# A change to a kernel

A Trainium2 kernel in raw Bass for eight cores. Each change is traced through the code before it is run; then its result is given, and at the end why.

## The inputs

From the reference program:

~~~python
kernel_name = 'mk_early_fusion_embed_d1_tok_img768_r4_5ec75c'
~~~

The reference program's inputs, by name, type and shape, before any split over the cores:

~~~text
x: float32 [32, 3, 96, 96]
x_txt: int32 [32, 128]
mask_BS_i1_0: int32 [32, 128]
L0_tok_gamma: float32 [3840]
L0_tok_beta: float32 [3840]
L0_tok_W: float32 [3840, 192]
L0_tok_b: float32 [192]
L0_txt_emb_word: float32 [8000, 192]
L0_txt_emb_pos: float32 [1024, 192]
L0_txt_emb_ln_s: float32 [192]
L0_txt_emb_ln_b: float32 [192]
L0_txt_Wq: float32 [4, 192, 192]
L0_txt_bq: float32 [4, 192]
L0_txt_Wk: float32 [4, 192, 192]
L0_txt_bk: float32 [4, 192]
L0_txt_Wv: float32 [4, 192, 192]
L0_txt_bv: float32 [4, 192]
L0_txt_Wo: float32 [4, 192, 192]
L0_txt_bo: float32 [4, 192]
L0_txt_ln1_s: float32 [4, 192]
L0_txt_ln1_b: float32 [4, 192]
L0_txt_W1: float32 [4, 192, 768]
L0_txt_b1: float32 [4, 768]
L0_txt_W2: float32 [4, 768, 192]
L0_txt_b2: float32 [4, 192]
L0_txt_ln2_s: float32 [4, 192]
L0_txt_ln2_b: float32 [4, 192]
L0_attn_Wi: float32 [192, 384]
L0_attn_bi: float32 [384]
L0_attn_Wconv: float32 [192, 4]
L0_attn_bconv: float32 [192]
L0_attn_Wdt: float32 [192, 192]
L0_attn_bdt: float32 [192]
L0_attn_WB: float32 [192, 3072]
L0_attn_bB: float32 [3072]
L0_attn_WC: float32 [192, 3072]
L0_attn_bC: float32 [3072]
L0_attn_A_log: float32 [192, 16]
L0_attn_D: float32 [192]
L0_attn_Wo: float32 [192, 192]
L0_attn_bo: float32 [192]
L0_ffn_slot_params: float32 [192, 8, 4]
L0_ffn_scale: float32 []
L0_ffn_W_down: float32 [8, 192, 24]
L0_ffn_b_down: float32 [8, 24]
L0_ffn_W_up: float32 [8, 24, 192]
L0_ffn_b_up: float32 [8, 192]
~~~

## The kernel

This version passes the check below. Parts that the changes do not touch are left out, as marked.

~~~python
from contextlib import ExitStack
import numpy as np
import concourse.bass as bass
from concourse import mybir
ALU = mybir.AluOpType
ACT = mybir.ActivationFunctionType
AX = mybir.AxisListType
F32 = mybir.dt.float32
BF16 = mybir.dt.bfloat16
F16 = mybir.dt.float16
I32 = mybir.dt.int32
P = 128
# ... lines 13 to 17 left out
S = 128
# ... lines 19 to 21 left out
NH = 12
DH = D // NH
# ... lines 24 to 29 left out
MASKED = -2.0 ** 50
# ... lines 31 to 34 left out
Q_SCALE = DH ** -0.5 / W_SCALE
SLOTS = 32
# ... lines 37 to 40 left out
ROW_GROUP = (1, 3, 0, 2)
# ... lines 42 to 134 left out
class SsmWeights:
# ... lines 136 to 144 left out
    def stage_buffers(self, sb):
        self.stage = sb("stage", [P, self.N_BUF, 3, self.COLUMNS])
        self.high = sb("high", [P, self.N_BUF, self.COLUMNS], F16)
    def piece(self, i):
        name, w = (("wB", self.wB), ("wC", self.wC))[i // (self.N_PIECES // 2)]
        c = i % (self.N_PIECES // 2) * self.COLUMNS
        return name, w, slice(c, c + self.COLUMNS)
    def load(self, sp, i):
        name, _, at = self.piece(i)
        w, st = self.io[name][:, at], self.stage[:, i % self.N_BUF]
# ... lines 155 to 161 left out
    def make_high(self, act, i):
        _, w, at = self.piece(i)
        self.wait_loaded(act, i)
        self.nc.scalar.mul(w[:, 0, at], self.stage[:, i % self.N_BUF, 0], W_SCALE)
        self.nc.scalar.mul(w[:, 2, at], self.stage[:, i % self.N_BUF, 1], W_SCALE)
        self.nc.scalar.mul(self.high[:, i % self.N_BUF], self.stage[:, i % self.N_BUF, 2], self.low_scale[:, 0:1]).then_inc(self.high_done, 1)
    def make_low(self, dve, i, part):
        _, w, at = self.piece(i)
        dve.wait_ge(self.high_done, i + 1)
        st, vector = self.stage[:, i % self.N_BUF], self.nc.vector
        if part == 0:
            vector.scalar_tensor_tensor(w[:, 1, at], st[:, 0], W_SCALE, w[:, 0, at], ALU.mult, ALU.subtract)
        else:
            vector.scalar_tensor_tensor(w[:, 3, at], st[:, 2], W_SCALE, self.high[:, i % self.N_BUF], ALU.mult, ALU.subtract).then_inc(self.low_done, 1)
def text_encoder(nc, io, sem, H, consts, weights, ssm_weights, small, key_bias, f_h, image_placed):
    ident, ident_bf, half, q_scale = (consts[k] for k in ("ident", "ident_bf", "half", "q_scale"))
    with ExitStack() as ctx:
# ... lines 179 to 182 left out
        xT16 = sb("xT16", [P, 2, 4, S], F16)
        v_sb = sb("v_sb", [P, 2, NH // 2, 3 * DH])
        ones_v = sb("ones_v", [P, 3 * DH])
        oT0, oT1 = sb("oT0", [P, S]), sb("oT1", [D1 + 1, S])
        log_den = sb("log_den", [P, 2, S])
        r_den0, r_den1 = sb("r_den0", [P, S]), sb("r_den1", [D1, S])
        xres = sb("xres", [P, 2, D])
        stats = sb("stats", [P, 6])
        mv = sb("mv", [P, 2, 2])
        rstd = sb("rstd", [P, 2])
        var_eps = sb("var_eps", [P, 2])
        h_b2 = sb("h_b2", [P, B, D])
        score = psum("txt_scores", [P, 4, 512])
        bank = [score[:, i] for i in range(4)] + [psum(f"txt_bank{i}", [P, 512]) for i in range(4, 8)]
        q16, q_masked = sb("q16", [P, 2, 3, S], F16), sb("q_masked", [P, 3, S], F16)
        q_valid = sb("q_valid", [P, 2, 3, S], F16)
        k16 = sb("k16", [P, 2, 2, 3, S], F16)
        neg_max = sb("neg_max", [P, 4, 3])
        shift = sb("shift", [P, 4, 3, S], BF16)
        probsT = sb("probsT", [P, 4, 3, S])
        fT, fT16 = sb("fT", [P, 2, NF * S]), sb("fT16", [P, 2, 2, NF * S], F16)
        row_max, no_key = sb("row_max", [P, B]), sb("no_key", [P, B], BF16)
        valid = sb("valid", [P, B, S], F16)
        pad_row, ones_row = sb("pad_row", [1, B, S], BF16), sb("ones_row", [1, P], BF16)
        s_const = sem("txt_constants_set")
        s_nk, s_nkp, s_valid = sem("no_key_steps"), sem("no_key_spread"), sem("valid_done")
        s_xT, s_xh, s_xl = sem("xT_done"), sem("xT_high"), sem("xT_low")
        s_sc, s_max, s_shift, s_scT, s_exp = sem("scores_done"), sem("max_done"), sem("shift_done"), sem("scoresT_done"), sem("exp_done")
        s_q, s_kv = sem("q_done"), sem("kv_done")
        s_kh, s_qh = sem("k_high"), sem("q_high")
        s_qe, s_ke, s_qv = sem("q_copied"), sem("k_copied"), sem("q_valid_done")
        s_pv, s_rd, s_rl, s_oTe = sem("pv_done"), sem("reciprocal_steps"), sem("last_reciprocal"), sem("oT_done")
        s_wo, s_xadd, s_st, s_stat = sem("wo_done"), sem("attn_added"), sem("attn_bn"), sem("attn_stats")
        s_h, s_pc, s_hb = sem("attn_h_written"), sem("attn_pool_steps"), sem("h_with_b2")
        s_ag, f_ag = sem("attn_aggr"), sem("ffn_aggr")
        f_1, f_g, f_2 = sem("ffn1_done"), sem("gelu_done"), sem("ffn2_done")
        f_c, f_st, f_stat = sem("ffn_added"), sem("ffn_bn"), sem("ffn_stats")
        f_pc = sem("ffn_pool_steps")
        f_fh, f_fl = sem("gelu_high"), sem("gelu_low")
        GELU_HALVES = ((0, 512), (512, NF * S))
        LAST = B - 1
        def attn_nth(g):
            return 2 * B * (g // B) + g % B
        def ffn_nth(w):
            return 2 * B * (w // B) + B + w % B
        def ffn1_banks(w):
            first, second = ((5, 0), (1, 2), (3, 4), (1, 2))[w % B]
            return bank[first][:, 0:512], bank[second][:, 0:256]
        def ffn2_out(w):
            return bank[0 if w % B == 1 else 6][:, 0:D]
        with nc.Block() as block:
            @block.sync
            def _(sp):
                def load_attn(l):
                    sp.wait_ge(weights.attn_low_done, l)
                    weights.load_attn(sp, l)
                def load_ffn(l):
                    sp.wait_ge(weights.ffn_low_done, l)
                    weights.load_ffn(sp, l)
                def load_rows(l):
                    sp.wait_ge(s_h, B * (l - 1) + 1)
                    weights.load_attn_rows(sp, l)
                    sp.wait_ge(f_h, B * l + 1)
                    weights.load_ffn_rows(sp, l)
                load_attn(1)
                load_ffn(1)
                sp.wait_ge(s_const, 2)
                ssm_weights.load(sp, 0)
                ssm_weights.load(sp, 1)
                small.load_late(sp)
                for l in range(1, L):
                    if l + 1 < L:
                        load_attn(l + 1)
                    ssm_weights.load(sp, 2 * l)
                    load_rows(l)
                    if l + 1 < L:
                        load_ffn(l + 1)
                    ssm_weights.load(sp, 2 * l + 1)
                small.wait_late(sp)
                sp.wait_ge(image_placed, 16 * B)
            @block.tensor
            def _(pe):
                def x_transposed(n, u, added):
                    if n:
                        pe.wait_ge(s_xl, n)
                    if added:
                        pe.wait_ge(s_xadd, added)
                    nc.tensor.transpose(bank[7][:, 0:S], H[:, u, 0:P], ident[:])
                    nc.tensor.transpose(bank[7][0:D1, S:2 * S], H[:, u, P:D], ident[:]).then_inc(s_xT, 1)
                def attn_x_transposed(g):
                    l, u = divmod(g, B)
                    pe.wait_ge(f_h, g + 1 if l else B)
                    x_transposed(attn_nth(g), u, l * B)
                def ffn_x_transposed(w):
                    l, u = divmod(w, B)
                    pe.wait_ge(s_h, w + 1)
                    x_transposed(ffn_nth(w), u, l * B + (2, 3, 3, 4)[u])
                def project_q(g):
                    l, u = divmod(g, B)
                    par = g % 2
                    w_qkv = weights.qkv[:, l % 2]
                    pe.wait_ge(s_xl, attn_nth(g) + 1)
                    if g:
                        pe.wait_ge(s_qe, g)
                    if g and u == 0:
                        pe.wait_ge(f_g, 2 * (g - 2) + 2)
                    for t in range(3):
                        for k, (a, b, rows) in enumerate(PASSES):
                            nc.tensor.matmul(bank[4][:, t * S:(t + 1) * S], w_qkv[0:rows, a, t * P:(t + 1) * P], xT16[0:rows, par, b, :],
                                             start=(k == 0), stop=(k == len(PASSES) - 1))
                    for k, (a, b, rows) in enumerate(PASSES):
                        last = nc.tensor.matmul(bank[4][:, 3 * S:3 * S + D1], xT16[0:rows, par, b, :], w_qkv[0:rows, a, 7 * P:QKV],
                                                start=(k == 0), stop=(k == len(PASSES) - 1))
                    last.then_inc(s_q, 1)
                def project_kv(g):
                    l, u = divmod(g, B)
                    par = g % 2
                    w_qkv = weights.qkv[:, l % 2]
                    pe.wait_ge(s_xl, attn_nth(g) + 1)
                    pe.wait_ge(weights.attn_low_done, l + 1)
                    if g:
                        pe.wait_ge(s_ke, g)
                    if g and u == 0:
                        pe.wait_ge(f_g, 2 * (g - B) + 1)
                    for t in (3, 4, 5):
                        for k, (a, b, rows) in enumerate(PASSES):
                            nc.tensor.matmul(bank[5][:, (t - 3) * S:(t - 2) * S], w_qkv[0:rows, a, t * P:(t + 1) * P], xT16[0:rows, par, b, :],
                                             start=(k == 0), stop=(k == len(PASSES) - 1))
                    for k, (a, b, rows) in enumerate(PASSES):
                        last = nc.tensor.matmul(bank[5][:, 3 * S:4 * S], xT16[0:rows, par, b, :], w_qkv[0:rows, a, 6 * P:7 * P],
                                                start=(k == 0), stop=(k == len(PASSES) - 1))
                    last.then_inc(s_kv, 1)
                def scores(g):
# ... lines 316 to 326 left out
                    for r0 in (0, 2):
                        for i in range(3):
                            for r in (r0, r0 + 1):
                                at = slice(32 * ROW_GROUP[r], 32 * ROW_GROUP[r] + 32)
                                last = nc.tensor.matmul(bank[r][:, i * S:(i + 1) * S], q16[at, g % 2, i, :], k16[at, g % 2, 0, i, :],
                                                        start=False, stop=True, skip_group_check=True)
                        last.then_inc(s_sc, 1)
                def scores_by_key(g, r0):
# ... lines 335 to 341 left out
                    for i in range(3):
                        for part in range(2):
                            for r in (r0, r0 + 1):
                                at = slice(32 * ROW_GROUP[r], 32 * ROW_GROUP[r] + 32)
                                last = nc.tensor.matmul(bank[r][:, i * S:(i + 1) * S], k16[at, g % 2, part, i, :], q_valid[at, g % 2, i, :],
                                                        start=False, stop=(part == 1), skip_group_check=True)
                    last.then_inc(s_scT, 1)
                def outputs(g):
# ... lines 350 to 356 left out
                    nc.tensor.matmul(bank[6][:, 2 * S:4 * S].rearrange("p (t s) -> p t s", t=2), ones_row[:],
                                     pad_row[:, u:u + 1].to_broadcast([1, 2, S]), start=True, stop=True)
                    for den, tile in ((0, 0), (1, 0), (None, 1)):
                        for odd in range(2):
                            for c in range(4):
                                pair = c if tile == 0 else 4 + c % 2
                                sums = den if tile == 0 else c // 2
                                h = 2 * pair + odd
                                r = next(r for r in range(4) if h in HEADS_OF_GROUP[r])
                                i = HEADS_OF_GROUP[r].index(h)
                                at = slice(DH * odd, DH * odd + 2 * DH)
                                out = bank[6][32 * c:32 * (c + 1), (2 * sums + tile) * S:(2 * sums + tile + 1) * S]
                                last = nc.tensor.matmul(out, ones_v[:, at] if sums else v_sb[:, g % 2, pair, at], probsT[:, r, i, :],
                                                        start=False, stop=(odd == 1), skip_group_check=True)
                    last.then_inc(s_pv, 1)
                def project_o(g):
                    l, u = divmod(g, B)
                    pe.wait_ge(s_oTe, g + 1)
                    pe.wait_ge(s_xl, attn_nth(l * B + LAST) + (1, 1, 2, 4)[u])
                    if g:
                        pe.wait_ge(s_xadd, g)
                    if u == 0:
                        weights.wait_attn_rows(pe, l)
                    nc.tensor.matmul(bank[7][:, 256:256 + D], oT0[:], weights.wo0[:, l % 2], start=True, stop=False)
                    nc.tensor.matmul(bank[7][:, 256:256 + D], oT1[:], weights.wo1[:, l % 2], start=False, stop=True).then_inc(s_wo, 1)
                def ffn1(w, chunks=(0, NF)):
                    l, u = divmod(w, B)
                    w1 = weights.w1[:, l % 2]
                    pe.wait_ge(s_xl, ffn_nth(w) + 1)
                    if u == 0 and chunks[0] == 0:
                        pe.wait_ge(weights.ffn_low_done, l + 1)
                        pe.wait_ge(s_ke, B * (l + 1))
                    elif u < 2:
                        pe.wait_ge(s_exp, 2 * B * (l + 1))
                    elif u == 2:
                        pe.wait_ge(s_exp, 2 * B * (l + 1))
                        pe.wait_ge(s_qe, B * (l + 1))
                    else:
                        pe.wait_ge(f_g, 2 * (w - 2) + 2)
                    for c in range(*chunks):
                        out = ffn1_banks(w)[c // 4][:, (c % 4) * S:(c % 4 + 1) * S]
                        for k, (a, b, rows) in enumerate(PASSES):
                            last = nc.tensor.matmul(out, w1[0:rows, a, c * P:(c + 1) * P], xT16[0:rows, w % 2, b, :],
                                                    start=(k == 0), stop=(k == len(PASSES) - 1))
                        if c in (3, NF - 1):
                            last.then_inc(f_1, 1)
                def ffn2(w):
                    l, u = divmod(w, B)
                    w2 = weights.w2[:, l % 2]
                    if u == 0:
                        pe.wait_ge(s_oTe, B * (l + 1))
                    elif u == 1:
                        pe.wait_ge(f_g, 2 * w)
                    else:
                        pe.wait_ge(f_c, w - (u == 2))
                    for c in range(NF):
                        if c in (0, 4):
                            pe.wait_ge(f_fl, 2 * w + 1 + c // 4)
                        for a, b in ((0, 0), (0, 1), (1, 0)):
                            last = nc.tensor.matmul(ffn2_out(w), fT16[:, w % 2, a, c * S:(c + 1) * S], w2[:, b, c, :],
                                                    start=(c + a + b == 0), stop=(c == NF - 1 and a == 1))
                    last.then_inc(f_2, 1)
                def rows_without_keys():
                    for u in range(B):
                        pe.wait_ge(s_nk, 2)
                        last = nc.tensor.matmul(bank[0][:, u * S:(u + 1) * S], no_key[:, u:u + 1].to_broadcast([P, P]), ident_bf[:],
                                                start=True, stop=True)
                    last.then_inc(s_nkp, 1)
                rows_without_keys()
                attn_x_transposed(0)
                project_kv(0)
                project_q(0)
                attn_x_transposed(1)
                pe.wait_ge(s_valid, 1)
                scores(0)
                project_kv(1)
                for l in range(L):
                    g = l * B
                    project_q(g + 1)
                    if l:
                        ffn2(g - 1)
                    attn_x_transposed(g + 2)
                    scores_by_key(g, 0)
                    scores_by_key(g, 2)
                    for u in range(B - 1):
                        scores(g + u + 1)
                        outputs(g + u)
                        if u + 2 < B:
                            project_kv(g + u + 2)
                        else:
                            ffn_x_transposed(g)
                        scores_by_key(g + u + 1, 0)
                        if u + 3 < B:
                            attn_x_transposed(g + u + 3)
                        if u + 2 < B:
                            project_q(g + u + 2)
                        else:
                            ffn1(g, (0, 4))
                        scores_by_key(g + u + 1, 2)
                        project_o(g + u)
                    ffn_x_transposed(g + 1)
                    outputs(g + LAST)
                    ffn1(g, (4, NF))
                    ffn1(g + 1)
                    ffn_x_transposed(g + 2)
                    project_o(g + LAST)
                    ffn1(g + 2)
                    ffn2(g)
                    ffn_x_transposed(g + 3)
                    ffn2(g + 1)
                    ffn1(g + 3)
                    if l + 1 < L:
                        attn_x_transposed(g + B)
                    ffn2(g + 2)
                    if l + 1 < L:
                        project_kv(g + B)
                        attn_x_transposed(g + B + 1)
                        project_q(g + B)
                        project_kv(g + B + 1)
                        scores(g + B)
                    else:
                        ffn2(g + 3)
            @block.scalar
            def _(act):
                def wait_last_reader(n):
                    l, u = divmod(n, 2 * B)
                    if u < B:
                        act.wait_ge(s_q, l * B + u + 1)
                        act.wait_ge(s_kv, l * B + u + 1)
                    else:
                        act.wait_ge(f_1, 2 * (l * B + u - B) + 2)
                def x_high(n):
                    act.wait_ge(s_xT, n + 1)
                    if n >= 2:
                        wait_last_reader(n - 2)
                    nc.scalar.copy(xT16[:, n % 2, 0, :], bank[7][:, 0:S])
                    nc.scalar.copy(xT16[0:D1, n % 2, 2:4, :],
                                   bank[7][0:D1, S:2 * S].unsqueeze(1).to_broadcast([D1, 2, S])).then_inc(s_xh, 1)
                def copy_v(g, b, pairs):
                    n = pairs.stop - pairs.start
                    return nc.scalar.mul(v_sb[:, g % 2, pairs, :].rearrange("p n (b e) -> p n b e", e=DH)[:, :, 0:3:2, :],
                                         b[:, 3 * S:3 * S + 2 * DH * n].rearrange("p (n b e) -> p n b e", b=2, e=DH), 1.0 / W_SCALE)
                def high_kv(g):
                    act.wait_ge(s_kv, g + 1)
                    if g >= 2:
                        act.wait_ge(s_scT, 2 * (g - 1))
                        act.wait_ge(s_pv, g - 1)
                    nc.scalar.mul(k16[:, g % 2, 0].rearrange("p t s -> p (t s)"), bank[5][:, 0:3 * S], 1.0 / W_SCALE)
                    copy_v(g, bank[5], slice(0, 4)).then_inc(s_kh, 1)
                def high_qv(g):
                    act.wait_ge(s_q, g + 1)
                    if g:
                        act.wait_ge(s_qe, g)
                    nc.scalar.mul(q_masked[:].rearrange("p t s -> p (t s)"), bank[4][:, 0:3 * S], q_scale[:, 0:1])
                    copy_v(g, bank[4], slice(4, 6)).then_inc(s_qh, 1)
                def probabilities(g, r0):
                    act.wait_ge(s_scT, 2 * g + r0 // 2 + 1)
                    if g:
                        act.wait_ge(s_pv, g)
                    nc.scalar.activation(probsT[:, r0:r0 + 2].rearrange("p r i s -> p r (i s)"), score[:, r0:r0 + 2, 0:3 * S],
                                         ACT.Exp).then_inc(s_exp, 1)
                def denominators(g):
                    n = 2 * ((B - 1) * (g // B) + g % B)
                    act.wait_ge(s_pv, g + 1)
                    if g:
                        act.wait_ge(s_oTe, g)
                    nc.scalar.activation(log_den[:, 0], bank[6][:, 2 * S:3 * S], ACT.Ln)
                    nc.scalar.activation(log_den[D1:P, 1], bank[6][D1:P, 3 * S:4 * S], ACT.Ln).then_inc(s_rd, 1)
                    act.wait_ge(s_rd, n + 1)
                    nc.scalar.activation(r_den0[:], log_den[:, 0], ACT.Exp, scale=-1.0)
                    nc.scalar.activation(r_den1[:], log_den[D1:P, 1], ACT.Exp, scale=-1.0).then_inc(s_rd, 1)
                def gelu(w):
                    if w >= 2:
                        act.wait_ge(f_2, w - 1)
                    for k, (lo, hi) in enumerate(GELU_HALVES):
                        act.wait_ge(f_1, 2 * w + k + 1)
                        nc.scalar.activation(fT[:, w % 2, lo:hi], ffn1_banks(w)[k], ACT.Gelu, scale=1.0 / W_SCALE).then_inc(f_g, 1)
                        act.wait_ge(f_g, 2 * w + k + 1)
                        nc.scalar.copy(fT16[:, w % 2, 0, lo:hi], fT[:, w % 2, lo:hi]).then_inc(f_fh, 1)
                act.wait_ge(s_const, 1)
                x_high(0)
                high_kv(0)
                high_qv(0)
                x_high(1)
                high_kv(1)
                for l in range(L):
                    g = l * B
                    high_qv(g + 1)
                    x_high(attn_nth(g + 2))
                    probabilities(g, 0)
                    probabilities(g, 2)
                    if l:
                        weights.ffn_high(act, l, 1)
                    if l == 1:
                        small.setup_act(act)
                    for u in range(B - 1):
                        denominators(g + u)
                        if u + 2 < B:
                            high_kv(g + u + 2)
                        else:
                            x_high(ffn_nth(g))
                        probabilities(g + u + 1, 0)
                        if u + 3 < B:
                            x_high(attn_nth(g + u + 3))
                        if u + 2 < B:
                            high_qv(g + u + 2)
                        probabilities(g + u + 1, 2)
                        if u == 0 and l + 1 < L:
                            weights.attn_high(act, l + 1)
                        if u == 1:
                            ssm_weights.make_high(act, 2 * l)
                    load_table(nc, GELU_SET)
                    x_high(ffn_nth(g + 1))
                    gelu(g)
                    x_high(ffn_nth(g + 2))
                    gelu(g + 1)
                    if l + 1 < L:
                        weights.ffn_high(act, l + 1, 0)
                    x_high(ffn_nth(g + 3))
                    gelu(g + 2)
                    ssm_weights.make_high(act, 2 * l + 1)
                    if l + 1 < L:
                        x_high(attn_nth(g + B))
                    gelu(g + 3)
                    if l + 1 < L:
                        load_table(nc, EXP_AND_LN)
                        high_kv(g + B)
                        x_high(attn_nth(g + B + 1))
                        high_qv(g + B)
                        high_kv(g + B + 1)
            @block.vector
            def _(dve):
                def x_low(n):
                    dve.wait_ge(s_xh, n + 1)
                    nc.vector.tensor_tensor(xT16[:, n % 2, 1, :], bank[7][:, 0:S], xT16[:, n % 2, 0, :], ALU.subtract)
                    nc.vector.tensor_tensor(xT16[D1:P, n % 2, 2, :], bank[7][0:D1, S:2 * S], xT16[0:D1, n % 2, 3, :],
                                            ALU.subtract).then_inc(s_xl, 1)
                def low_k(g):
                    dve.wait_ge(s_kh, g + 1)
                    nc.vector.scalar_tensor_tensor(k16[:, g % 2, 1].rearrange("p t s -> p (t s)"), bank[5][:, 0:3 * S], 1.0 / W_SCALE,
                                                   k16[:, g % 2, 0].rearrange("p t s -> p (t s)"), ALU.mult, ALU.subtract).then_inc(s_ke, 1)
                def halves_q(g):
# ... lines 599 to 618 left out
                    nc.vector.bn_aggr(mv[:, par, :], stats[:]).then_inc(aggregated, 1)
                    dve.wait_ge(aggregated, g + 1)
                    nc.vector.tensor_scalar(var_eps[:, par:par + 1], mv[:, par, 1:2], EPS_TXT, None, ALU.add).then_inc(ready, 1)
                    nc.vector.scalar_tensor_tensor(xres[:, par, :], xres[:, par, :], mv[:, par, 0:1], scale,
                                                   ALU.subtract, ALU.mult).then_inc(stepped, 1)
                def residual_stats(g):
                    l = g // B
                    if g % B == 0:
                        weights.wait_attn_rows(dve, l)
                    dve.wait_ge(s_xadd, g + 1)
                    centred(g % 2, g, s_st, s_ag, s_stat, weights.ln1_s[:, l % 2])
                def attention_norm(g):
                    l, u = divmod(g, B)
                    dve.wait_ge(s_st, 2 * g + 2)
                    dve.wait_ge(s_pc, g + 1)
                    nc.vector.scalar_tensor_tensor(H[:, u, :], xres[:, g % 2, :], rstd[:, g % 2:g % 2 + 1], weights.ln1_b[:, l % 2],
                                                   ALU.mult, ALU.add).then_inc(s_h, 1)
                def ffn_norm(w):
                    l, u = divmod(w, B)
                    dve.wait_ge(f_st, 2 * w + 2)
                    dve.wait_ge(f_pc, w + 1)
                    dve.wait_ge(s_hb, w + 1)
                    nc.vector.scalar_tensor_tensor(H[:, u, :], xres[:, w % 2, :], rstd[:, w % 2:w % 2 + 1], weights.ln2_b[:, l % 2],
                                                   ALU.mult, ALU.add).then_inc(f_h, 1)
                def negative_max(g, r0):
                    dve.wait_ge(s_sc, 2 * g + r0 // 2 + 1)
                    if g:
                        dve.wait_ge(s_shift, 4 * (g - 1) + r0 + 2)
                    nc.vector.tensor_reduce(neg_max[:, r0:r0 + 2, :], score[:, r0:r0 + 2, 0:3 * S].rearrange("p r (i s) -> p r i s", i=3),
                                            AX.X, ALU.max, negate=True).then_inc(s_max, 1)
                def reciprocal(g):
                    dve.wait_ge(s_pv, g + 1)
                    nc.vector.reciprocal(r_den0[:], bank[6][:, 2 * S:3 * S])
                    nc.vector.reciprocal(r_den1[:], bank[6][D1:P, 3 * S:4 * S]).then_inc(s_rl, 1)
                def normalise(g):
                    l, u = divmod(g, B)
                    if u < LAST:
                        dve.wait_ge(s_rd, 2 * (LAST * l + u) + 2)
                    else:
                        dve.wait_ge(s_rl, l + 1)
                    if g:
                        dve.wait_ge(s_wo, g)
                    nc.vector.tensor_tensor(oT0[:], bank[6][:, 0:S], r_den0[:], ALU.mult)
                    nc.vector.tensor_tensor(oT1[0:D1], bank[6][0:D1, S:2 * S], r_den1[:], ALU.mult).then_inc(s_oTe, 1)
                def gelu_low(w):
                    for k, (lo, hi) in enumerate(GELU_HALVES):
                        dve.wait_ge(f_fh, 2 * w + k + 1)
                        nc.vector.tensor_tensor(fT16[:, w % 2, 1, lo:hi], fT[:, w % 2, lo:hi], fT16[:, w % 2, 0, lo:hi], ALU.subtract).then_inc(f_fl, 1)
                def ffn_residual(w):
                    l, u = divmod(w, B)
                    par = w % 2
                    dve.wait_ge(f_2, w + 1)
                    dve.wait_ge(s_hb, w + 1)
                    if u >= 2:
                        dve.wait_ge(f_h, B + w - 1)
                    else:
                        dve.wait_ge(s_h, w + 3)
                    nc.vector.scalar_tensor_tensor(xres[:, par, :], ffn2_out(w), 1.0 / W_SCALE, h_b2[:, u, :], ALU.mult, ALU.add).then_inc(f_c, 1)
# ... lines 677 to 697 stand in the diff
                for part in range(3):
                    weights.ffn_low(dve, 0, part)
                low_k(1)
                negative_max(0, 0)
                negative_max(0, 2)
                for l in range(L):
                    g = l * B
                    halves_q(g + 1)
                    if l:
                        ffn_residual(g - 1)
                    x_low(attn_nth(g + 2))
                    if l:
                        ffn_norm(g - 1)
                    if l == 1:
                        small.setup_dve(dve)
                    for u in range(B - 1):
                        if u:
                            residual(g + u - 1)
                        negative_max(g + u + 1, 0)
                        negative_max(g + u + 1, 2)
                        if u:
                            residual_stats(g + u - 1)
                        normalise(g + u)
                        if u + 2 < B:
                            low_k(g + u + 2)
                        else:
                            x_low(ffn_nth(g))
                        if u:
                            attention_norm(g + u - 1)
                        if u == 0 and l:
                            weights.ffn_low(dve, l, 0)
                        if u == 1 and l:
                            weights.ffn_low(dve, l, 2)
                        if u + 3 < B:
                            x_low(attn_nth(g + u + 3))
                        if u + 2 < B:
                            halves_q(g + u + 2)
                        if u == 0 and l:
                            weights.ffn_low(dve, l, 1)
                        if u == 1 and l:
                            ssm_weights.make_low(dve, 2 * l - 1, 0)
                        if u == 2 and l:
                            ssm_weights.make_low(dve, 2 * l - 1, 1)
                        if u == 2 and l + 1 < L:
                            weights.attn_low(dve, l + 1, 0)
                    residual(g + LAST - 1)
                    residual_stats(g + LAST - 1)
                    x_low(ffn_nth(g + 1))
                    if l + 1 < L:
                        weights.attn_low(dve, l + 1, 1)
                    attention_norm(g + LAST - 1)
                    reciprocal(g + LAST)
                    normalise(g + LAST)
                    weights.wait_ffn_rows(dve, l)
                    gelu_low(g)
                    x_low(ffn_nth(g + 2))
                    residual(g + LAST)
                    residual_stats(g + LAST)
                    gelu_low(g + 1)
                    attention_norm(g + LAST)
                    if l == 1:
                        small.setup_slots(dve)
                    ffn_residual(g)
                    x_low(ffn_nth(g + 3))
                    ffn_norm(g)
                    ssm_weights.make_low(dve, 2 * l, 0)
                    ffn_residual(g + 1)
                    gelu_low(g + 2)
                    ffn_norm(g + 1)
                    ssm_weights.make_low(dve, 2 * l, 1)
                    if l + 1 < L:
                        x_low(attn_nth(g + B))
                    else:
                        gelu_low(g + 3)
                    ffn_residual(g + 2)
                    if l + 1 < L:
                        low_k(g + B)
                        x_low(attn_nth(g + B + 1))
                    ffn_norm(g + 2)
                    if l + 1 < L:
                        halves_q(g + B)
                        gelu_low(g + 3)
                        low_k(g + B + 1)
                        negative_max(g + B, 0)
                        negative_max(g + B, 2)
                    else:
                        ffn_residual(g + 3)
                        for part in range(2):
                            ssm_weights.make_low(dve, 2 * l + 1, part)
                        ffn_norm(g + 3)
            @block.gpsimd
            def _(pool):
                def attention_rstd(g):
                    par = g % 2
                    pool.wait_ge(s_stat, g + 1)
                    if g % B >= 2:
                        pool.wait_ge(s_h, g - 1)
                    elif g >= B:
                        pool.wait_ge(f_h, B + g - 1)
                    nc.gpsimd.tensor_tensor(rstd[:, par:par + 1], var_eps[:, par:par + 1], half[:], ALU.pow).then_inc(s_pc, 1)
                def ffn_rstd(w):
                    par = w % 2
                    pool.wait_ge(f_stat, w + 1)
                    if w % B >= 2:
                        pool.wait_ge(f_h, B + w - 1)
                    else:
                        pool.wait_ge(s_h, w + 3)
                    nc.gpsimd.tensor_tensor(rstd[:, par:par + 1], var_eps[:, par:par + 1], half[:], ALU.pow).then_inc(f_pc, 1)
                def h_plus_b2(w):
                    l, u = divmod(w, B)
                    if u == 0:
                        weights.wait_ffn_rows(pool, l)
                    pool.wait_ge(s_h, w + 1)
                    nc.gpsimd.tensor_tensor(h_b2[:, u, :], H[:, u, :], weights.b2_rows[:, l % 2], ALU.add).then_inc(s_hb, 1)
                def shifts(g, r0):
                    pool.wait_ge(s_max, 2 * g + r0 // 2 + 1)
                    if g:
                        pool.wait_ge(s_scT, 2 * (g - 1) + r0 // 2 + 1)
                    for r in (r0, r0 + 1):
                        nc.gpsimd.tensor_tensor(shift[:, r], key_bias[:, g % B:g % B + 1, :].to_broadcast([P, 3, S]),
                                                neg_max[:, r].unsqueeze(2).to_broadcast([P, 3, S]), ALU.add).then_inc(s_shift, 1)
                for l in range(L):
                    g = l * B
                    shifts(g, 0)
                    shifts(g, 2)
                    if l:
                        ffn_rstd(g - 1)
                    if l == 1:
                        small.setup_pool(pool)
                    for u in range(B - 1):
                        shifts(g + u + 1, 0)
                        shifts(g + u + 1, 2)
                        if u:
                            attention_rstd(g + u - 1)
                        if u:
                            h_plus_b2(g + u - 1)
                    attention_rstd(g + LAST - 1)
                    h_plus_b2(g + LAST - 1)
                    attention_rstd(g + LAST)
                    h_plus_b2(g + LAST)
                    for u in range(B - 1):
                        ffn_rstd(g + u)
                    if l + 1 == L:
                        ffn_rstd(g + LAST)
def text_layout(x):
    def with_bias(w, b):
        return np.concatenate([w, b[:, None, :]], axis=1)
    wq = with_bias(x["L0_txt_Wq"], x["L0_txt_bq"])
    wk = with_bias(x["L0_txt_Wk"], x["L0_txt_bk"])
    wv = with_bias(x["L0_txt_Wv"], x["L0_txt_bv"])
    wq_tiles = np.zeros((L, D + 1, 3 * P), np.float32)
    wk_tiles = np.zeros((L, D + 1, 3 * P), np.float32)
    for r in range(4):
        for i, h in enumerate(HEADS_OF_GROUP[r]):
            for a in (i * P + 32 * ROW_GROUP[r], i * P + 32 * ROW_GROUP[r] + DH):
                wq_tiles[:, :, a:a + DH] = wq[:, :, DH * h:DH * h + DH]
                wk_tiles[:, :, a:a + DH] = wk[:, :, DH * h:DH * h + DH]
    wo = with_bias(x["L0_txt_Wo"], x["L0_txt_bo"])
    return dict(
        q_scale=np.where(np.arange(P) % 32 < DH, 0.0, Q_SCALE).astype(np.float32)[:, None],
        emb=x["L0_txt_emb_word"], pos=x["L0_txt_emb_pos"][:S],
        emb_ln_s=x["L0_txt_emb_ln_s"], emb_ln_b=x["L0_txt_emb_ln_b"],
        wqkv=np.concatenate([wq_tiles, wk_tiles, wv], axis=2), wo=wo,
        w1=with_bias(x["L0_txt_W1"], x["L0_txt_b1"]), w2=x["L0_txt_W2"], b2=x["L0_txt_b2"],
        ln1_s=x["L0_txt_ln1_s"], ln1_b=x["L0_txt_ln1_b"], ln2_s=x["L0_txt_ln2_s"], ln2_b=x["L0_txt_ln2_b"],
    )
PD = 16 * 16 * 15
WF = 3 * 18 * 18
CH = 108
NCH = WF // CH
N_TILES = 2
TOK_ROWS = B * N_IMG // N_TILES
def patch_embedding(nc, io, sem, H, H_img, consts, weights, small, key_bias, f_h, s_back):
    ident, half, band, q_scale = consts["ident"], consts["half"], consts["band"], consts["q_scale"]
    R = TOK_ROWS
    with ExitStack() as ctx:
        def sb(name, shape, dt=F32):
            return ctx.enter_context(nc.sbuf_tensor(name, shape, dt, side="right"))
        xw = sb("tok_x", [R, N_TILES, WF])
        w5 = sb("tok_w5", [CH, 5, NCH, D])
        g5 = sb("tok_g5", [CH, 5, NCH])
        b5 = sb("tok_b5", [CH, 5, NCH])
# ... lines 880 to 899 left out
        s_gw, s_const = sem("tok_w_steps"), sem("tok_const_ready")
# ... lines 901 to 917 left out
        with nc.Block() as block:
# ... lines 919 to 947 left out
            def _(dve):
# ... lines 949 to 994 left out
                nc.vector.tensor_scalar(key_bias[:].rearrange("p b s -> p (b s)"), mask_i[:], 0.0, MASKED,
                                        ALU.is_le, ALU.mult).then_inc(s_kb, 1)
# ... lines 997 to 1021 left out
                nc.vector.tensor_copy(const_rows[:], tb[5][:, 0:D]).then_inc(s_const, 1)
                dve.wait_ge(s_const, 1)
# ... lines 1024 to 1105 left out
def core_layout(x, core):
    mine = slice(core * B, (core + 1) * B)
# ... lines 1108 to 1186 left out
def ssm_and_slots(nc, io, sem, H, H_img, consts, ssm_weights, small):
    wB, wC = ssm_weights.wB, ssm_weights.wC
# ... lines 1189 to 1191 left out
    with ExitStack() as ctx:
# ... lines 1193 to 1197 left out
        with ExitStack() as tmp:
# ... lines 1199 to 1237 left out
            with nc.Block() as block:
                @block.tensor
                def _(pe):
                    def one_tile(tile, bank, w0, w1, c0, x0, x1, done):
                        at = slice(c0 + tile * P, c0 + (tile + 1) * P)
                        nc.tensor.matmul(bank[:, 0:W2T], w0[:, at], x0, start=True, stop=False)
                        last = nc.tensor.matmul(bank[:, 0:W2T], w1[:, at], x1, start=False, stop=True)
# ... lines 1245 to 1319 left out
                    def scan_steps(j, first, last_pair):
# ... lines 1321 to 1324 left out
                        for n in range(UNITS):
# ... lines 1326 to 1330 left out
                            if m == UNITS // 2:
                                pe.wait_ge(ssm_weights.low_done, ssm_weights.N_PIECES)
# ... lines 1333 to 1672 left out
def slot_experts(nc, io, sem, H, H_img, xt0, xt1, c_all, pb, small):
    with ExitStack() as ctx:
# ... lines 1675 to 1684 left out
        def block_of(e):
            row = EXPERT_ROWS * (e % EXPERTS_PER_CHUNK)
            return row, e // EXPERTS_PER_CHUNK, slice(NP_ * e, NP_ * (e + 1))
        with nc.Block() as block:
# ... lines 1689 to 1696 left out
            def _(pe):
# ... lines 1698 to 1708 left out
                for b in range(B):
                    at = slice(SLOTS * b, SLOTS * (b + 1))
                    nc.tensor.matmul(pb[b][:, D:2 * D], c_all[at, N_IMG:T], y_slots[at, :], start=True, stop=True)
                    nc.tensor.matmul(pb[4 + b][0:N_IMG, 0:D], c_all[at, 0:N_IMG], y_slots[at, :], start=True, stop=True).then_inc(o_mm, 1)
# ... lines 1713 to 1768 left out
def build(nc, io):
    with ExitStack() as ctx:
# ... lines 1771 to 1788 left out
        with ExitStack() as text_ctx:
# ... lines 1790 to 1793 left out
            ssm_weights = SsmWeights(nc, right_sb, sem, io, weights.low_scale)
            ssm_weights.stage_buffers(right_sb)
            text_encoder(nc, io, sem, H, consts, weights, ssm_weights, small, key_bias, f_h, image_placed)
        ssm_and_slots(nc, io, sem, H, H_img, consts, ssm_weights, small)
def kernel(**inputs):
# ... lines 1799 to 1802 left out
    shared = {**text_layout(x), **tok_layout(x), **ssm_layout(x),
              "ident": np.eye(P, dtype=np.float32), "band": np.where(far, MASKED, 0.0).astype(np.float32)}
# ... lines 1805 to 1808 left out
    for name, a in {**shared, **own[0]}.items():
        io[name] = nc.dram_tensor(f"in_{name}", a.shape, mybir.dt.from_np(a.dtype), kind="ExternalInput").ap()
    io["out"] = nc.dram_tensor("out_h", (B, T, D), F32, kind="ExternalOutput").ap()
# ... lines 1812 to 1815 left out
~~~

## The check

Each version is built for the chip and then run in the instruction-level simulator with its race detector on. The run must end, and the outputs must be finite and agree with the reference within bounds. A version can fail by a data race, a semaphore race, a deadlock, NaN or inf, wrong values, a read of memory that it has not written, or a refusal by the build. The simulator fills memory that was never written with NaN and refuses most reads of bytes that still belong to an earlier tile. The race detector takes semaphore waits and drains, with what follows from them, as order. Queue order serves between TensorE's matmuls and transposes, except in the row-tile case below; on another engine it does not order a compute instruction's write after an earlier compute instruction's read, whatever the distance. It also counts as data races, when nothing orders them, two engines on one PSUM bank and 32-partition quadrant, reads included; two matmuls from different row tiles of one tiling mode into one bank and quadrant; and two Pool instructions in which different Q7 cores both read or both write the same 16 partitions, the cores being counted from each operand's start partition. A wait on an engine's compute instruction covers its earlier compute instructions. Most reads of SBUF or PSUM bytes last written under another tensor's name are refused, padding included.

## Change 1, to the kernel above

~~~diff
--- before.py
+++ after.py
@@ -677,21 +677,15 @@
                     dve.wait_ge(f_c, w + 1)
                     centred(par, w, f_st, f_ag, f_stat, weights.ln2_s[:, l % 2])
                 nc.vector.tensor_reduce(row_max[:], key_bias[:], AX.X, ALU.max).then_inc(s_nk, 1)
-                nc.vector.memset(xT16[:, :, 3], 1.0)
-                nc.vector.memset(oT1[:], 1.0)
-                nc.vector.memset(ones_row[:], 1.0)
-                nc.vector.memset(v_sb[:], 0.0)
-                nc.vector.memset(ones_v[:], 1.0).then_inc(s_const, 1)
                 dve.wait_ge(s_nk, 1)
                 nc.vector.tensor_scalar(no_key[:], row_max[:], 0.5 * MASKED, None, ALU.is_le).then_inc(s_nk, 1)
-                nc.vector.memset(ssm_weights.stage[:, :, 2], 0.0).then_inc(s_const, 1)
-                dve.wait_ge(s_const, 2)
-                nc.vector.memset(ones_v[:, DH:2 * DH], 0.0)
+                nc.vector.memset(oT1[:], 1.0)
+                nc.vector.memset(ones_row[:], 1.0).then_inc(s_const, 1)
+                x_low(0)
                 dve.wait_ge(s_nkp, 1)
                 no_keys = bank[0][:].rearrange("p (b s) -> p b s", b=B)
                 nc.vector.tensor_scalar(valid[:], no_keys, -1.0, 1.0, ALU.mult, ALU.add)
                 nc.vector.tensor_scalar(pad_row[:], no_keys[0:1], float(N_PAD), None, ALU.mult).then_inc(s_valid, 1)
-                x_low(0)
                 low_k(0)
                 halves_q(0)
                 x_low(1)
~~~

### Trace

1. The diff has one hunk, at the head of the Vector stream in `text_encoder`.
 - Removed: the memsets of `xT16[:, :, 3]`, `v_sb`, `ones_v` (to 1.0, then `[:, DH:2 * DH]` to 0.0) and `ssm_weights.stage[:, :, 2]`.
 - Removed: two `s_const` increments and `dve.wait_ge(s_const, 2)`.
 - Kept, but moved after `no_key`: the memsets of `oT1` and `ones_row`, the latter now carrying the only `s_const` increment.
 - Moved: `x_low(0)` goes ahead of `dve.wait_ge(s_nkp, 1)`.

2. Does the moved `x_low(0)` close a cycle? It waits `s_xh` 1. Scalar's `x_high(0)` needs `s_const` 1, now given by `ones_row` just before, and `s_xT` 1. Tensor gives `s_xT` in `attn_x_transposed(0)`, after `rows_without_keys()`, which needs `s_nk` 2 from `row_max` and `no_key`, both earlier on Vector. `s_nkp` comes from Tensor without any need of `x_low`. The chain runs: `row_max`, `no_key`, transpose, `x_high(0)`, `x_low(0)`. No cycle.

3. Do `valid` and `pad_row` lose an order? They still follow `dve.wait_ge(s_nkp, 1)` and still raise `s_valid`, which Tensor awaits before `scores(0)`. Bank 0 is read under the same wait as before; `x_low(0)` reads bank 7. That part holds.

4. Who satisfies `sp.wait_ge(s_const, 2)` on the Sync queue? The semaphore is `sem("txt_constants_set")`, local to `text_encoder`; the `s_const` of `patch_embedding` is another semaphore, `tok_const_ready`. The old increments were `ones_v` and `stage`, making 2. The new total from the replaced block is 1, and no other printed line raises it. Sync therefore stops after `load_attn(1)` and `load_ffn(1)`, and `ssm_weights.load(sp, 0)` is never issued.

5. When would that stop the other engines? Scalar first needs such a load in `ssm_weights.make_high(act, 0)`, called at l = 0, u = 1, where `self.wait_loaded(act, 0)` blocks. Before it, in u = 0, Scalar runs `denominators(0)`, which waits `s_pv` 1, so `outputs(0)` on Tensor has run by then. This hang is certain if execution gets that far, but it lies behind `outputs(0)`.

6. Who writes `ones_v` now? Nothing: its only printed writers were the two removed memsets, and it is allocated inside this function. `outputs(0)` uses `ones_v[:, at] if sums else v_sb[...]`. With den = 1, tile = 0, `sums` is 1, so all eight matmuls of that round take `ones_v`; for odd = 0 `at` is columns 0 to 31, for odd = 1 columns 16 to 47. All 48 columns over 128 partitions are read with no write under that name.

7. Who writes the middle of `v_sb`? `copy_v` writes block positions `0:3:2` of three, that is columns 0–15 and 32–47 of each pair. Columns 16–31 came only from `nc.vector.memset(v_sb[:], 0.0)`. The den = 0 round, before the `ones_v` round, reads 0–31 or 16–47, so each matmul includes the unwritten 16 columns.

8. Who writes `xT16` slot 3? `x_high` writes `xT16[0:D1, n % 2, 2:4, :]` and `x_low` writes `xT16[D1:P, n % 2, 2, :]`. D is 192, so D1 is 64, and partitions 64–127 of slot 3 are left unwritten. The weights come from `with_bias`, with D + 1 = 193 rows, so a bias row at partition 64 is the evident use. The table `PASSES` is left out, so the row count is not shown; if a pass has 65 rows, `project_kv(0)` already meets the unwritten row. Steps 6 and 7 do not depend on it.

9. Does anything stop the run before `outputs(0)`? `project_kv(0)` and `project_q(0)` wait `s_xl` 1, met by `x_low(0)`. The `s_const` wait on Scalar is met. `load_attn(1)` and `load_ffn(1)` stand ahead of Sync's stop, and layer 0 does not need the SSM pieces before step 5.

10. Two faults are certain: reads of unwritten `v_sb` and `ones_v` in `outputs(0)`, perhaps of `xT16` earlier, and the unsatisfiable `s_const` 2. The reads come first in execution. The bytes are either never written, and so hold the NaN fill, or last written under an earlier tensor's name. The forecast is a failure by reading unwritten memory, with NaN or the later hang as the other possible labels.

Verdict before the run: it reads memory that it has not written, or goes out of bounds (chance of passing: 2 in 100).

### Result

The version read memory that it had not written, or went out of bounds.

~~~text
RuntimeError: Attempt to read data for sbuf tensor xT16 (id: 86) accessed memory that's partially uninitialized
~~~

## Trying a fix

Step 8 found it: xT16 in the message is the tensor whose slot 3 lost its memset, partitions 64–127 included. The memsets named in steps 4, 6 and 7 must return too, with s_const 2; if the left-out lines of halves_q read valid with no wait of their own behind it, valid also needs a Vector wait now that x_low(0) precedes it.

~~~diff
--- before.py
+++ after.py
@@ -680,11 +680,18 @@
                 dve.wait_ge(s_nk, 1)
                 nc.vector.tensor_scalar(no_key[:], row_max[:], 0.5 * MASKED, None, ALU.is_le).then_inc(s_nk, 1)
+                nc.vector.memset(xT16[:, :, 3], 1.0)
+                nc.vector.memset(v_sb[:], 0.0)
+                nc.vector.memset(ones_v[:], 1.0)
                 nc.vector.memset(oT1[:], 1.0)
                 nc.vector.memset(ones_row[:], 1.0).then_inc(s_const, 1)
                 x_low(0)
+                nc.vector.memset(ssm_weights.stage[:, :, 2], 0.0).then_inc(s_const, 1)
+                dve.wait_ge(s_const, 2)
+                nc.vector.memset(ones_v[:, DH:2 * DH], 0.0)
                 dve.wait_ge(s_nkp, 1)
                 no_keys = bank[0][:].rearrange("p (b s) -> p b s", b=B)
                 nc.vector.tensor_scalar(valid[:], no_keys, -1.0, 1.0, ALU.mult, ALU.add)
                 nc.vector.tensor_scalar(pad_row[:], no_keys[0:1], float(N_PAD), None, ALU.mult).then_inc(s_valid, 1)
+                dve.wait_ge(s_valid, 1)
                 low_k(0)
                 halves_q(0)
~~~

The xT16 and v_sb fills precede s_const 1, so Scalar's writes follow them; ones_v is finished before s_valid, and Sync gets its count of 2. The early no_key and x_low(0) remain. Moving x_low(0) removed the path s_xl, s_q, s_qh that ordered valid before halves_q(0); the new wait on s_valid replaces it without a cycle. The remaining risk is another order in left-out lines that rested on the old position, which looks small. Chance of passing: 90 in 100.

The patched version passed the check.

The run confirms the patched version in the simulator; it was not run on a chip. The patch cures the fault but adds order: `ones_v` is filled before `s_const` 1, though `outputs(0)` already follows `s_valid`, so `x_high(0)` again waits for fills that the change had taken away. "valid also needs a Vector wait" guesses at left-out lines of `halves_q`; no run tested `dve.wait_ge(s_valid, 1)` alone.

## Why change 1 failed

The check's rule decides: a matmul's read must not touch bytes that nothing wrote. With the memset of `xT16[:, :, 3]` gone, the printed writers leave only partitions 64–127 of slot 3 of `xT16` unwritten. Before the change that memset stood ahead of `s_const` 1, and `act.wait_ge(s_const, 1)`, then `s_xh` and `s_xl`, ordered it before the first matmul that reads `xT16`. By the code a chip would be harmed (not run): the matmuls would multiply leftover bytes with what are evidently the bias rows (`PASSES` is left out), and Sync would wait for ever for a second increment.

The trace in hindsight. The forecast was right. Step 8 decided the reported fault and named `project_kv(0)` as the possible first reader. It rested partly on the left-out `PASSES`, and step 10 kept it at "perhaps of `xT16` earlier". The result settles that doubt: `xT16` was read first, before `outputs(0)`.

Steps 4, 6 and 7 hold by the code: one `s_const` increment against a wait of 2, eight `ones_v` matmuls with den = 1, and unwritten `v_sb` columns 16–31. The failing run reported none of those faults; the patched version has none of them.

Of the waits behind `valid` and `pad_row`, step 3 checked only Tensor's on `s_valid`. In its old place `x_low(0)` ordered `valid` before `halves_q(0)` through `s_xl`, `s_q` and `s_qh`, and the move took that path away; it matters only if the left-out lines of `halves_q` read `valid`, as the name `q_valid` suggests, with no wait of their own behind it.

To carry over. When a change removes initial memsets, subtract every remaining writer's partitions and slots from each buffer, then ask which instruction first reads the remainder, constant bias rows included. Recount the semaphore increments that left with the memsets against every wait on them.
